# A change to a kernel

A Trainium2 kernel in raw Bass. Each change is traced through the code before it is run; then its result is given, and at the end why.

## The inputs

From the reference program:

~~~python
kernel_name = 'mk_macaron_d1_jaxref_r4_82e7c3'
_drawn_inputs = setup_inputs
def setup_inputs(seed: int=0):
    np.random.seed(seed)
    _w = jnp.asarray
    def _L0_attn_setup():
        import jax, jax.numpy as jnp
        import numpy as np
        B, L, E, H = (1, 1024, 256, 16)
        D = E // H
        EPS = 1e-06
        key = jax.random.key(seed)
        k1, k2, k3 = jax.random.split(key, 3)
        x = jax.random.normal(k1, (B, L, E), dtype=jnp.float32)
        qkv_w = jax.random.normal(k2, (E, 3 * E), dtype=jnp.float32) / np.sqrt(E)
        qkv_b = jnp.zeros((3 * E,), dtype=jnp.float32)
        out_w = jax.random.normal(k3, (E, E), dtype=jnp.float32) / np.sqrt(E)
        out_b = jnp.zeros((E,), dtype=jnp.float32)
        return {'x': x, 'qkv_w': qkv_w, 'qkv_b': qkv_b, 'out_w': out_w, 'out_b': out_b}
    _L0_attn_in = _L0_attn_setup()
    def _L0_ffn_setup():
        import jax, jax.numpy as jnp
        import numpy as np
        DIM = 256
        HIDDEN = 768
        SCALE = 1.0 / 127.0
        def _dequant(w_int, dtype):
            return w_int.astype(dtype) * jnp.asarray(SCALE, dtype)
        key = jax.random.key(seed)
        k_x, k_g, k_u, k_d = jax.random.split(key, 4)
        x = jax.random.normal(k_x, (4, 512, DIM), dtype=jnp.float32)
        w_gate = jax.random.randint(k_g, (HIDDEN, DIM), -127, 128, dtype=jnp.int32)
        w_up = jax.random.randint(k_u, (HIDDEN, DIM), -127, 128, dtype=jnp.int32)
        w_down = jax.random.randint(k_d, (DIM, HIDDEN), -127, 128, dtype=jnp.int32)
        return {'x': x, 'w_gate': w_gate, 'w_up': w_up, 'w_down': w_down}
    _L0_ffn_in = _L0_ffn_setup()
    _d = {'L0_attn_x': _L0_attn_in['x'], 'L0_attn_qkv_w': _L0_attn_in['qkv_w'], 'L0_attn_qkv_b': _L0_attn_in['qkv_b'], 'L0_attn_out_w': _L0_attn_in['out_w'], 'L0_attn_out_b': _L0_attn_in['out_b'], 'L0_ffn_w_gate': _L0_ffn_in['w_gate'], 'L0_ffn_w_up': _L0_ffn_in['w_up'], 'L0_ffn_w_down': _L0_ffn_in['w_down']}
    _x0 = _d['L0_attn_x']
    _d['L0_attn_x'] = jax.random.normal(jax.random.fold_in(jax.random.key(seed), 1), (8, 1024, 256), dtype=_x0.dtype)
    del _x0
    return _d
def setup_inputs(seed=0):
    import zlib
    import numpy as np
    out = dict(_drawn_inputs(seed))
    spreads = {'L0_attn_qkv_b': (0.0, 2.0), 'L0_attn_out_b': (0.0, 2.0)}
    factors = {'L0_attn_qkv_w': 24.792, 'L0_attn_out_w': 8.0}
    for name, (base, spread) in spreads.items():
        noise = np.random.default_rng([zlib.crc32(name.encode()), seed]).standard_normal(out[name].shape)
        drawn = base * np.exp(spread * noise) if base else spread * noise
        out[name] = jnp.asarray(drawn.astype(out[name].dtype))
    for name, factor in factors.items():
        out[name] = (out[name] * factor).astype(out[name].dtype)
    return out
~~~

## The kernel

This version passes the check below. Parts that the changes do not touch are left out, as marked.

~~~python
from contextlib import ExitStack
import concourse.bass as bass
from concourse import mybir
FP32 = mybir.dt.float32
FP16 = mybir.dt.float16
I32 = mybir.dt.int32
ALU = mybir.AluOpType
ACT = mybir.ActivationFunctionType
AX = mybir.AxisListType
P = 128
B, L, E, H = 8, 1024, 256, 16
D = E // H
F = 768
HALF = L // 2
T = HALF // P
KE = E // P
KF = F // P
LN_EPS = 1e-5
DEN_EPS = 1e-6
W_SCALE = 1.0 / 127.0
XN_UP = 1024.0
H_UP = 0.5
W_UP = 1024.0
O_UP = 4.0
LIMITS = ((128.0, 0.0), (128.0, 0.0), (128.0, 0.0), (16.0, 2.0 ** -6), (16.0, 2.0 ** -6), (4096.0, 0.0))
NL = len(LIMITS)
BIG = 0
TR = 4
DOWN = 6
NUM = 6
STATE = 7
LAG = 2
NS = 2 * KF
N_LN = 6
N_GU = 4 * KF
N_DN = 8
N_CH = 2 * T
N_PROJ = 8
N_VP = 4
def build(nc, x, w_gate, w_up, w_down, w_qkv, b_cols, b_v, w_out, b_out, out):
    x_t = x.rearrange("b (h t p) e -> b h p t e", h=2, p=P)
    out_t = out.rearrange("b (h t p) e -> b h p t e", h=2, p=P)
    with ExitStack() as ctx:
        def sb(name, shape, dt=FP32):
            return ctx.enter_context(nc.sbuf_tensor(name, shape, dt))
        def sem(name):
            return ctx.enter_context(nc.semaphore(name))
        ps = ctx.enter_context(nc.psum_tensor("ps", [P, 8, 512], FP32))
        wg = sb("wg", [P, KE, F])
        wu = sb("wu", [P, KE, F])
        wd = sb("wd", [P, KF, E])
        wqkv = sb("wqkv", [P, KE, 3 * E])
        wo = sb("wo", [P, KE, E])
        bqk = sb("bqk", [P, 4])
        minus_bqk = sb("minus_bqk", [P, 4])
        bv_row = sb("bv_row", [1, E])
        bo_row = sb("bo_row", [1, E])
        bv = sb("bv", [P, E])
        bo = sb("bo", [P, E])
        ident = sb("ident", [P, P])
        ident16 = sb("ident16", [P, P], FP16)
        causal = sb("causal", [P, P])
        same_head = sb("same_head", [P, P])
        parity = sb("parity", [P, 2])
        ones = sb("ones", [P, HALF])
        minus_half = sb("minus_half", [P, T])
        den_eps = sb("den_eps", [P, 1])
        wg16 = sb("wg16", [P, KE, F], FP16)
        wu16 = sb("wu16", [P, KE, F], FP16)
        wd16 = sb("wd16", [P, KF, E], FP16)
# ... lines 71 to 100 left out
        elu_m = sb("elu_m", [P, 2, HALF])
# ... lines 102 to 123 left out
        ffn_w_ready = sem("ffn_w_ready")
        consts_ready = sem("consts_ready")
        setup_steps = sem("setup_steps")
        bias_rows_done = sem("bias_rows_done")
        bias_ready = sem("bias_ready")
        limits_ready = sem("limits_ready")
        absmax_ready = sem("absmax_ready")
        check_steps = sem("check_steps")
        branch_ready = sem("branch_ready")
        att_hi_done = sem("att_hi_done")
        ffn_w16_ready = sem("ffn_w16_ready")
        split_ready = sem("split_ready")
        x_loaded = [sem("x_loaded_a"), sem("x_loaded_b")]
        x_stored = [sem("x_stored_a"), sem("x_stored_b")]
        stats_done = sem("stats_done")
        sums_done = sem("sums_done")
        mean_done = sem("mean_done")
        var_ready = sem("var_ready")
        rstd_ready = sem("rstd_ready")
        xn_ready = sem("xn_ready")
# ... lines 144 to 153 left out
        o_hi_done = sem("o_hi_done")
        o_lo_done = sem("o_lo_done")
        dn_done = sem("dn_done")
        res_done = sem("res_done")
        xb_done = sem("xb_done")
        vp_done = sem("vp_done")
        v_done = sem("v_done")
        proj_done = sem("proj_done")
        relu_done = sem("relu_done")
        elu_done = sem("elu_done")
        kq_done = sem("kq_done")
        kt_done = sem("kt_done")
        ktok_done = sem("ktok_done")
        qz_done = sem("qz_done")
        kcum_done = sem("kcum_done")
        z_done = sem("z_done")
        den_done = sem("den_done")
        den_copied = sem("den_copied")
        rden_done = sem("rden_done")
# ... lines 173 to 181 left out
        def either(eng, program):
            eng.wait_ge(branch_ready, 1)
            split = eng.value_load(use_split[0:1, 0:1], min_val=0, max_val=1)
            with eng.If(split == 0):
                program(False)
            with eng.Else():
                program(True)
        def v_heads(t, f):
            return v_tok[:, t, f * 8:f * 8 + 8, 0:D]
        def v_padded(t, h):
            flat = v_tok[:, t].rearrange("p h d -> p (h d)")
            at = 2 * D * h - D * (h % 2)
            return flat[:, at:at + 2 * D]
        @block.sync
        def _(sp):
            def load_ffn(i, dst, src):
                sp.dma_start(dst[:, :, :].bitcast(I32),
                             src.rearrange("(k p) n -> p k n", p=P)).then_inc(ffn_w_loaded[i], 16)
            sp.dma_start(xin[:, 0], x_t[0, 0]).then_inc(x_loaded[0], 16)
            load_ffn(0, wg, w_gate)
            sp.dma_start(bqk[:, :], b_cols).then_inc(biases_loaded, 16)
            sp.dma_start(bv_row[:, :], b_v).then_inc(biases_loaded, 16)
            sp.dma_start(bo_row[:, :], b_out).then_inc(biases_loaded, 16)
# ... lines 205 to 224 left out
        def _(pool):
# ... lines 226 to 236 left out
            nc.gpsimd.affine_select(out=heads, in_=heads, compare_op=ALU.is_ge, fill=0.0,
                                    base=0, pattern=[[-D, P // D], [0, D]], channel_multiplier=1).then_inc(consts_ready, 1)
            pool.wait_ge(consts_ready, 2)
            nc.gpsimd.affine_select(out=heads, in_=heads, compare_op=ALU.is_ge, fill=0.0,
                                    base=D - 1, pattern=[[D, P // D], [0, D]], channel_multiplier=-1).then_inc(consts_ready, 1)
            def pow_rstd(at):
                pool.wait_ge(var_ready, at)
                nc.gpsimd.tensor_tensor(rstd[:, :], var_eps[:, :], minus_half[:, :], ALU.pow).then_inc(rstd_ready, 1)
            def add_b_out(b, h):
                pool.wait_ge(res_done, b * N_DN + (2 * h + 2 + 2))
                nc.gpsimd.tensor_tensor(xb[:, h], xr[:, h], bo[:, :].unsqueeze(1).broadcast_to([P, T, E]),
                                        ALU.add).then_inc(xb_done, 1)
            def attention_in(b, h):
                for f in range(KE):
                    pool.wait_ge(kq_done, b * N_PROJ + (4 * h + f + 1 + 2))
                    for v in range(2):
                        last = nc.gpsimd.tensor_tensor(qz[:, f, v, :], qT[:, f, :],
                                                       parity[:, v:v + 1].broadcast_to([P, HALF]), ALU.mult)
                    last.then_inc(qz_done, 1)
                for f in range(KE):
                    pool.wait_ge(kcum_done, b * 4 + (2 * h + f + 1))
                    nc.gpsimd.tensor_tensor(z[:, f, :], qT[:, f, :], kcum[:, h, f, :], ALU.mult).then_inc(z_done, 1)
            def lo_of_h(split, b, ffn, tiles):
                if split:
                    for s in tiles:
                        pool.wait_ge(h_hi_done, b * N_GU + (NS * ffn + s + 1))
                        nc.gpsimd.tensor_tensor(hT16[:, s // KF, s % KF, 1, :], h32[:, s % 2, :],
                                                hT16[:, s // KF, s % KF, 0, :], ALU.subtract).then_inc(h_lo_done, 1)
            def lo_of_o(split, b, h, chunks):
                if split:
                    for c in chunks:
                        tok = slice(c * P, c * P + P)
                        pool.wait_ge(o_hi_done, b * N_CH + (T * h + c + 1))
                        nc.gpsimd.tensor_tensor(oT16[:, :, 1, tok], o32[:, :, tok], oT16[:, :, 0, tok],
                                                ALU.subtract).then_inc(o_lo_done, 1)
            def program(split):
                with pool.Fori(0, B) as b:
                    ln = b * N_LN
                    lo_of_h(split, b, 0, range(1))
                    pow_rstd(ln + 2)
                    lo_of_h(split, b, 0, range(1, 8))
                    pow_rstd(ln + 3)
                    lo_of_h(split, b, 0, range(8, NS))
                    attention_in(b, 0)
                    pow_rstd(ln + 4)
                    add_b_out(b, 0)
                    lo_of_o(split, b, 0, range(1))
                    add_b_out(b, 1)
                    lo_of_o(split, b, 0, range(1, T))
                    attention_in(b, 1)
                    pow_rstd(ln + 5)
                    lo_of_o(split, b, 1, range(T))
                    lo_of_h(split, b, 1, range(2))
                    pow_rstd(ln + 6)
                    lo_of_h(split, b, 1, range(2, 5))
                    pow_rstd(ln + 7)
                    lo_of_h(split, b, 1, range(5, NS))
            pow_rstd(1)
            for i, (w, w16) in enumerate(((wg, wg16), (wu, wu16), (wd, wd16))):
                pool.wait_ge(ffn_w_ready, i + 1)
                nc.gpsimd.tensor_scalar(w16[:, :, :], w[:, :, :], LIMITS[i][0], -LIMITS[i][0], ALU.min,
                                        ALU.max).then_inc(ffn_w16_ready, 1)
            pool.wait_ge(limits_ready, 1)
            nc.gpsimd.partition_all_reduce(absmax_all[:, :], absmax[:, :], P,
                                           bass.bass_isa.ReduceOp.max).then_inc(absmax_ready, 1)
            either(pool, program)
        @block.scalar
        def _(act):
            def copy_xt(split, h, at):
                act.wait_ge(xt_done, at)
                if split:
                    nc.scalar.activation(xT16[:, h, :, 0, :], tr16[:, 0], ACT.Copy).then_inc(xt_copied, 1)
                else:
                    nc.scalar.activation(xT[:, h], ps[:, TR:TR + KE, :], ACT.Copy).then_inc(xt_copied, 1)
            def hi_of_xn(split, at):
                if split:
                    act.wait_ge(xn_ready, at)
                    nc.scalar.activation(xn16[:, :, 0, :], xn[:, :, :], ACT.Copy).then_inc(xn_hi_done, 1)
            def hi_of_h(split, b, ffn, s):
                if split:
                    act.wait_ge(h_done, b * N_GU + (NS * ffn + s + 1 + 2))
                    nc.scalar.activation(hT16[:, s // KF, s % KF, 0, :], h32[:, s % 2, :],
                                         ACT.Copy).then_inc(h_hi_done, 1)
            def gate(split, b, ffn, tiles, xn_at=None, copy=None):
                c_gate = W_SCALE / XN_UP
                for s in tiles:
                    n = NS * ffn + s
                    act.wait_ge(gu_done, b * N_GU + (n + 1))
                    act.wait_ge(h_done, b * N_GU + (n - 1 + 2))
                    nc.scalar.activation(silu[:, s % 2, :], ps[:, BIG + 2 * (s % 2), :], ACT.Silu,
                                         scale=c_gate).then_inc(silu_done, 1)
                    if s == tiles[-1] and xn_at is not None:
                        hi_of_xn(split, xn_at)
                    if s == tiles[-1] and copy is not None:
                        copy_xt(split, *copy)
                    hi_of_h(split, b, ffn, s)
            def attention(split, b, h, next_h, next_ln):
                c_att = 1.0 / (XN_UP * (W_UP if split else 1.0))
                for j in range(4):
                    bias = bqk[:, j:j + 1]
                    minus_bias = minus_bqk[:, j:j + 1]
                    act.wait_ge(proj_done, b * N_PROJ + (4 * h + j + 1))
                    act.wait_ge(kq_done, b * N_PROJ + (4 * h + j - 1 + 2))
                    nc.scalar.activation(elu_m[:, j % 2, :], ps[:, BIG + j, :], ACT.Relu, bias=minus_bias,
                                         scale=-c_att).then_inc(relu_done, 1)
                    nc.scalar.activation(elu_r[:, j % 2, :], ps[:, BIG + j, :], ACT.Relu, bias=bias, scale=c_att)
                    act.wait_ge(relu_done, b * N_PROJ + (4 * h + j + 1))
                    nc.scalar.activation(elu_e[:, j % 2, :], elu_m[:, j % 2, :], ACT.Exp,
                                         scale=-1.0).then_inc(elu_done, 1)
                for i in range(2):
                    act.wait_ge(kt_done, b * N_VP + (2 * h + i + 1))
                    nc.scalar.activation(k_tok[:, 2 * i:2 * i + 2, :],
                                         ps[:, TR + i, :].rearrange("p (t e) -> p t e", t=2),
                                         ACT.Copy).then_inc(ktok_done, 1)
                act.wait_ge(den_done, b * 2 + (h + 1))
                nc.scalar.activation(den[:, :, :], ps[:, TR:TR + KE, :], ACT.Identity,
                                     bias=den_eps[:, 0:1]).then_inc(den_copied, 1)
                hi_of_xn(split, next_ln)
                for c in range(T):
                    if c == 2:
                        copy_xt(split, next_h, next_ln)
                    if split:
                        tok = slice(c * P, c * P + P)
                        act.wait_ge(o_done, b * N_CH + (T * h + c + 1))
                        nc.scalar.activation(oT16[:, :, 0, tok], o32[:, :, tok], ACT.Copy).then_inc(o_hi_done, 1)
            def program(split):
                copy_xt(split, 0, 1)
                if split:
                    for w, w16 in ((wqkv, wqkv16), (wo, wo16)):
                        nc.scalar.activation(w16[:, :, 0, :], w[:, :, :], ACT.Copy, scale=W_UP).then_inc(att_hi_done, 1)
                with act.Fori(0, B) as b:
                    ln = b * N_LN
                    gate(split, b, 0, range(3), xn_at=ln + 2)
                    gate(split, b, 0, range(3, 5))
                    copy_xt(split, 1, ln + 2)
                    gate(split, b, 0, range(5, 10), xn_at=ln + 3)
                    gate(split, b, 0, range(10, NS), copy=(0, ln + 3))
                    nc.scalar.activation(spare_exp[:, 0:1], den_eps[:, 0:1], ACT.Exp)
                    attention(split, b, 0, 1, ln + 4)
                    attention(split, b, 1, 0, ln + 5)
                    gate(split, b, 1, range(4), xn_at=ln + 6)
                    gate(split, b, 1, range(4, 6), copy=(1, ln + 6))
                    gate(split, b, 1, range(6, 9), xn_at=ln + 7)
                    gate(split, b, 1, range(9, NS))
                    copy_xt(split, 0, ln + 7)
            def float32_of(i, w):
                act.wait_ge(ffn_w_loaded[i], 16)
                nc.scalar.activation(w[:, :, :], w[:, :, :].bitcast(I32), ACT.Copy).then_inc(ffn_w_ready, 1)
            float32_of(0, wg)
            float32_of(1, wu)
            hi_of_xn(True, 1)
            float32_of(2, wd)
            either(act, program)
        @block.vector
        def _(dve):
            def lo_of_attention_weights():
                for i, (w, w16) in enumerate(((wqkv, wqkv16), (wo, wo16))):
                    dve.wait_ge(att_hi_done, i + 1)
                    last = nc.vector.scalar_tensor_tensor(out=w16[:, :, 1, :], in0=w[:, :, :], scalar=W_UP,
                                                          in1=w16[:, :, 0, :], op0=ALU.mult, op1=ALU.subtract)
                last.then_inc(split_ready, 1)
            def ln_stats(src, at, load=None):
                up = XN_UP
                if load is not None:
                    dve.wait_ge(*load)
                for t in range(T):
                    last = nc.vector.bn_stats(stats[:, t, :], src[:, t, :])
                last.then_inc(stats_done, 1)
                dve.wait_ge(stats_done, at)
                mean_e, dev_e, mean_o, dev_o = (stats[:, :, i] for i in (1, 2, 4, 5))
                nc.vector.tensor_tensor(mean2[:, :], mean_e, mean_o, ALU.add)
                nc.vector.tensor_tensor(gap[:, :], mean_e, mean_o, ALU.subtract)
                nc.vector.scalar_tensor_tensor(out=dev[:, :], in0=dev_e, scalar=E * LN_EPS, in1=dev_o,
                                               op0=ALU.add, op1=ALU.add).then_inc(sums_done, 1)
                dve.wait_ge(sums_done, at)
                nc.vector.tensor_scalar(mean[:, :], mean2[:, :], 0.5, None, ALU.mult)
                nc.vector.scalar_tensor_tensor(out=gap2[:, :], in0=gap[:, :], scalar=0.25 / (up * up), in1=gap[:, :],
                                               op0=ALU.mult, op1=ALU.mult).then_inc(mean_done, 1)
                dve.wait_ge(mean_done, at)
                nc.vector.scalar_tensor_tensor(out=var_eps[:, :], in0=dev[:, :], scalar=1.0 / (E * up * up), in1=gap2[:, :],
                                               op0=ALU.mult, op1=ALU.add).then_inc(var_ready, 1)
            def ln_apply(src, at, before=None):
                dve.wait_ge(rstd_ready, at)
                if before is not None:
                    dve.wait_ge(xt_done, before)
                for t in range(T):
                    last = nc.vector.tensor_scalar(xn[:, t, :], src[:, t, :], mean[:, t:t + 1],
                                                   rstd[:, t:t + 1], ALU.subtract, ALU.mult)
                last.then_inc(xn_ready, 1)
            def lo_of_xn(split, at):
                if split:
                    dve.wait_ge(xn_hi_done, at)
                    nc.vector.tensor_tensor(xn16[:, :, 1, :], xn[:, :, :], xn16[:, :, 0, :],
                                            ALU.subtract).then_inc(xn_lo_done, 1)
            def lo_of_xt(split, h, at):
                if split:
                    dve.wait_ge(xt_done, at)
                    nc.vector.tensor_copy(xT16[:, h, :, 1, :], tr16[:, 1]).then_inc(xt_lo_done, 1)
            def gate_times_up(split, b, ffn, tiles):
                c_up = W_SCALE * (H_UP if split else 1.0) / XN_UP
                for s in tiles:
                    n = NS * ffn + s
                    dve.wait_ge(silu_done, b * N_GU + (n + 1))
                    if split:
                        dve.wait_ge(h_lo_done, b * N_GU + (n - 1 + 2))
                    nc.vector.scalar_tensor_tensor(out=h32[:, s % 2, :] if split else hT[:, s // KF, s % KF, :],
                                                   in0=ps[:, BIG + 2 * (s % 2) + 1, :],
                                                   scalar=c_up, in1=silu[:, s % 2, :],
                                                   op0=ALU.mult, op1=ALU.mult).then_inc(h_done, 1)
            def residual(split, b, ffn, h):
                c_down = 0.5 * W_SCALE / (H_UP if split else 1.0)
                if ffn == 0:
                    dve.wait_ge(x_stored[h], b * 16 + 16)
                for i in range(2):
                    src = (xr if ffn else xin)[:, h, 2 * i:2 * i + 2, :]
                    dve.wait_ge(dn_done, b * N_DN + (4 * ffn + 2 * h + i + 1))
                    nc.vector.scalar_tensor_tensor(out=xr[:, h, 2 * i:2 * i + 2, :],
                                                   in0=ps[:, DOWN + i, :].rearrange("p (t e) -> p t e", t=2),
                                                   scalar=c_down, in1=src,
                                                   op0=ALU.mult, op1=ALU.add).then_inc(res_done, 1)
            def q_or_k(b, h, tiles):
                for j in tiles:
                    dst = (qT, kT)[j // 2][:, j % 2, :]
                    dve.wait_ge(elu_done, b * N_PROJ + (4 * h + j + 1))
                    nc.vector.tensor_tensor(dst, elu_e[:, j % 2, :], elu_r[:, j % 2, :], ALU.add).then_inc(kq_done, 1)
            def v_bank(split, b, h, i):
                c_att = 1.0 / (XN_UP * (W_UP if split else 1.0))
                dve.wait_ge(vp_done, b * N_VP + (2 * h + i + 1))
                for t in (2 * i, 2 * i + 1):
                    last = nc.vector.scalar_tensor_tensor(
                        out=v_tok[:, t, :, 0:D],
                        in0=ps[:, TR + i, (t % 2) * E:(t % 2) * E + E].rearrange("p (h d) -> p h d", d=D),
                        scalar=c_att, in1=bv[:, :].rearrange("p (h d) -> p h d", d=D),
                        op0=ALU.mult, op1=ALU.add)
                last.then_inc(v_done, 1)
            def k_and_v(split, b, h):
                q_or_k(b, h, range(2, 3))
                v_bank(split, b, h, 0)
                q_or_k(b, h, range(3, 4))
                v_bank(split, b, h, 1)
            def scan(b, h):
                for f in range(KE):
                    dve.wait_ge(kq_done, b * N_PROJ + (4 * h + 2 + f + 1 + 2))
                    if h:
                        dve.wait_ge(kcum_done, b * 4 + (f + 1))
                    nc.vector.tensor_tensor_scan(kcum[:, h, f, :], ones[:, :], kT[:, f, :],
                                                 kcum[:, 0, f, HALF - 1:HALF] if h else 0.0,
                                                 ALU.mult, ALU.add).then_inc(kcum_done, 1)
            def attention_chunks(split, b, h, ln, next_h):
                o = o32 if split else oT
                for c in range(T):
                    n = T * h + c
                    for i in range(2):
                        dve.wait_ge(s_done, b * 2 * N_CH + (2 * n + i + 1))
                        nc.vector.tensor_tensor(
                            scores[:, 2 * i:2 * i + 2].rearrange("p g f v q -> p (g f v) q"),
                            ps[:, BIG + 2 * i:BIG + 2 * i + 2, :].rearrange("p g (x q) -> p (g x) q", q=P),
                            causal[:, :].unsqueeze(1).broadcast_to([P, 8, P]), ALU.mult).then_inc(masked, 1)
                    if n < N_CH - 1:
                        dve.wait_ge(ku_done, b * (N_CH - 1) + (n + 1))
                        nc.vector.tensor_tensor(state[:, :, :],
                                                ps[:, STATE, 0:KE * P].rearrange("p (f e) -> p f e", f=KE),
                                                same_head[:, :].unsqueeze(1).broadcast_to([P, KE, P]),
                                                ALU.mult).then_inc(state_done, 1)
                    tok = slice(c * P, c * P + P)
                    if c == 0:
                        ln_apply(xr[:, next_h], ln, ln - 1)
                        dve.wait_ge(den_copied, b * 2 + (h + 1))
                    if c == 1:
                        lo_of_xn(split, ln)
                    if c == 2:
                        lo_of_xt(split, next_h, ln)
                    nc.vector.reciprocal(rden[:, :, tok], den[:, :, tok]).then_inc(rden_done, 1)
                    dve.wait_ge(rden_done, b * N_CH + (n + 1))
                    dve.wait_ge(pv_done, b * N_CH + (n + 1))
                    nc.vector.scalar_tensor_tensor(out=o[:, :, tok],
                                                   in0=ps[:, NUM, 0:KE * P].rearrange("p (f q) -> p f q", f=KE),
                                                   scalar=O_UP if split else 1.0, in1=rden[:, :, tok],
                                                   op0=ALU.mult, op1=ALU.mult).then_inc(o_done, 1)
                if h:
                    nc.vector.memset(state[:, :, :], 0.0).then_inc(state_done, 1)
            def attention_residual(split, b, h):
                c_op = 1.0 / (O_UP * W_UP) if split else 1.0
                dve.wait_ge(xb_done, b * 2 + (h + 1))
                for i in range(2):
                    dve.wait_ge(op_done, b * N_VP + (2 * h + i + 1))
                    nc.vector.scalar_tensor_tensor(out=xr[:, h, 2 * i:2 * i + 2, :],
                                                   in0=ps[:, TR + i, :].rearrange("p (t e) -> p t e", t=2),
                                                   scalar=c_op, in1=xb[:, h, 2 * i:2 * i + 2, :],
                                                   op0=ALU.mult, op1=ALU.add).then_inc(res2_done, 1)
            def own_residual(b, ffn, h):
                dve.wait_ge(res_done, b * N_DN + (4 * ffn + 2 * h + 2 + 2))
            nc.vector.memset(ones[:, :], 1.0).then_inc(setup_steps, 1)
            nc.vector.memset(state[:, :, :], 0.0).then_inc(state_done, 1)
# ... lines 531 to 544 left out
            def largest(i, w):
                return nc.vector.tensor_reduce(absmax[:, i:i + 1], w, AX.XY if i < NL - 1 else AX.X, ALU.max,
                                               apply_absolute_value=True)
            dve.wait_ge(ffn_w_ready, 1)
            largest(0, wg[:, :, :])
            dve.wait_ge(biases_loaded, 16 * 3)
            nc.vector.tensor_scalar(minus_bqk[:, :], bqk[:, :], -1.0, None, ALU.mult)
            dve.wait_ge(bias_rows_done, 1)
            nc.vector.tensor_copy(bv[:, :], ps[:, TR, 0:E])
            nc.vector.tensor_copy(bo[:, :], ps[:, TR, E:2 * E]).then_inc(bias_ready, 1)
            ln_apply(xin[:, 0], 1)
            dve.wait_ge(ffn_w_ready, 2)
            largest(1, wu[:, :, :])
            lo_of_xn(True, 1)
            dve.wait_ge(bias_ready, 1)
            largest(NL - 1, bv[:, :])
            dve.wait_ge(ffn_w_ready, 3)
            largest(2, wd[:, :, :])
            dve.wait_ge(att_w_loaded[0], 16)
            largest(3, wqkv[:, :, :])
            dve.wait_ge(att_w_loaded[1], 16)
            last = largest(4, wo[:, :, :])
            last.then_inc(limits_ready, 1)
            dve.wait_ge(absmax_ready, 1)
            nc.vector.tensor_tensor(below[:, :], absmax_all[0:1, :], upper[:, :], ALU.is_le)
            nc.vector.tensor_tensor(above[:, :], absmax_all[0:1, :], lower[:, :], ALU.is_ge).then_inc(check_steps, 1)
            dve.wait_ge(check_steps, 1)
            nc.vector.tensor_tensor(within[:, :], below[:, :], above[:, :], ALU.mult).then_inc(check_steps, 1)
            dve.wait_ge(check_steps, 2)
            nc.vector.tensor_reduce(all_within[:, :], within[:, :], AX.X, ALU.min).then_inc(check_steps, 1)
            dve.wait_ge(check_steps, 3)
            nc.vector.tensor_copy(use_split[:, :], all_within[:, :]).then_inc(branch_ready, 1)
            def program(split):
                lo_of_xt(split, 0, 1)
                if split:
                    lo_of_attention_weights()
                with dve.Fori(0, B) as b:
                    ln = b * N_LN
                    gate_times_up(split, b, 0, range(1))
                    ln_stats(xin[:, 1], ln + 2, (x_loaded[1], b * 16 + 16))
                    gate_times_up(split, b, 0, range(1, 2))
                    ln_apply(xin[:, 1], ln + 2, ln + 1)
                    gate_times_up(split, b, 0, range(2, 3))
                    lo_of_xn(split, ln + 2)
                    gate_times_up(split, b, 0, range(3, 5))
                    lo_of_xt(split, 1, ln + 2)
                    gate_times_up(split, b, 0, range(5, 8))
                    residual(split, b, 0, 0)
                    own_residual(b, 0, 0)
                    ln_stats(xr[:, 0], ln + 3)
                    gate_times_up(split, b, 0, range(8, 9))
                    ln_apply(xr[:, 0], ln + 3, ln + 2)
                    gate_times_up(split, b, 0, range(9, 10))
                    lo_of_xn(split, ln + 3)
                    gate_times_up(split, b, 0, range(10, NS))
                    lo_of_xt(split, 0, ln + 3)
                    q_or_k(b, 0, range(2))
                    residual(split, b, 0, 1)
                    k_and_v(split, b, 0)
                    scan(b, 0)
                    own_residual(b, 0, 1)
                    ln_stats(xr[:, 1], ln + 4)
                    attention_chunks(split, b, 0, ln + 4, 1)
                    q_or_k(b, 1, range(2))
                    attention_residual(split, b, 0)
                    k_and_v(split, b, 1)
                    scan(b, 1)
                    dve.wait_ge(res2_done, b * 4 + 2)
                    ln_stats(xr[:, 0], ln + 5)
                    attention_chunks(split, b, 1, ln + 5, 0)
                    gate_times_up(split, b, 1, range(2))
                    attention_residual(split, b, 1)
                    dve.wait_ge(res2_done, b * 4 + 4)
                    ln_stats(xr[:, 1], ln + 6)
                    gate_times_up(split, b, 1, range(2, 3))
                    ln_apply(xr[:, 1], ln + 6, ln + 5)
                    gate_times_up(split, b, 1, range(3, 4))
                    lo_of_xn(split, ln + 6)
                    gate_times_up(split, b, 1, range(4, 6))
                    lo_of_xt(split, 1, ln + 6)
                    ln_stats(xin[:, 0], ln + 7, (x_loaded[0], b * 16 + 32))
                    gate_times_up(split, b, 1, range(6, 7))
                    ln_apply(xin[:, 0], ln + 7, ln + 6)
                    gate_times_up(split, b, 1, range(7, 8))
                    residual(split, b, 1, 0)
                    gate_times_up(split, b, 1, range(8, 9))
                    lo_of_xn(split, ln + 7)
                    gate_times_up(split, b, 1, range(9, NS))
                    lo_of_xt(split, 0, ln + 7)
                    residual(split, b, 1, 1)
            either(dve, program)
        @block.tensor
        def _(pe):
            HI, LO = 0, 1
            def product(dst, terms):
                for i, (stationary, moving) in enumerate(terms):
                    last = nc.tensor.matmul(dst, stationary, moving, start=(i == 0), stop=(i == len(terms) - 1))
                return last
            def transpose_xn(split, at):
                if split:
                    pe.wait_ge(xn_lo_done, at)
                    for r in (HI, LO):
                        for f in range(KE):
                            for t in range(T):
                                last = nc.tensor.transpose(tr16[:, r, f, t * P:t * P + P],
                                                           xn16[:, t, r, f * P:f * P + P], ident16[:, :])
                else:
                    pe.wait_ge(xn_ready, at)
                    for f in range(KE):
                        for t in range(T):
                            last = nc.tensor.transpose(ps[:, TR + f, t * P:t * P + P],
                                                       xn[:, t, f * P:f * P + P], ident[:, :])
                last.then_inc(xt_done, 1)
            def wait_xt(split, at):
                pe.wait_ge(xt_copied, at)
                if split:
                    pe.wait_ge(xt_lo_done, at)
            def gate_up(split, b, ffn, s):
                h, m = divmod(s, KF)
                pe.wait_ge(h_done, b * N_GU + (NS * ffn + s - 1 + 2))
                cols = slice(m * P, m * P + P)
                for j in range(2):
                    if split:
                        w = (wg16, wu16)[j]
                        terms = [(w[:, k, cols], xT16[:, h, k, r, :]) for k in range(KE) for r in (HI, LO)]
                    else:
                        w = (wg, wu)[j]
                        terms = [(w[:, k, cols], xT[:, h, k, :]) for k in range(KE)]
                    last = product(ps[:, BIG + 2 * (s % 2) + j, :], terms)
                last.then_inc(gu_done, 1)
            def down(split, b, ffn, s):
                h, k = divmod(s, KF)
                pe.wait_ge(h_lo_done if split else h_done, b * N_GU + (NS * ffn + s + 1 + 2))
                for i in range(2):
                    if k == 0:
                        pe.wait_ge(res_done, b * N_DN + (4 * ffn + 2 * h + i - 1 + 2))
                    for t in (2 * i, 2 * i + 1):
                        tok = slice(t * P, t * P + P)
                        dst = ps[:, DOWN + i, (t % 2) * E:(t % 2) * E + E]
                        parts = [hT16[:, h, k, r, tok] for r in (HI, LO)] if split else [hT[:, h, k, tok]]
                        for r, part in enumerate(parts):
                            last = nc.tensor.matmul(dst, part, (wd16 if split else wd)[:, k, :],
                                                    start=(k == 0 and r == 0 and t % 2 == 0), stop=(k == KF - 1),
                                                    skip_group_check=True)
                    if k == KF - 1:
                        last.then_inc(dn_done, 1)
            pairs = ((HI, HI), (HI, LO), (LO, HI))
            def q_or_k(split, h, j):
                col = j * P
                if split:
                    terms = [(wqkv16[:, k, s, col:col + P], xT16[:, h, k, r, :])
                             for k in range(KE) for s, r in pairs]
                else:
                    terms = [(wqkv[:, k, col:col + P], xT[:, h, k, :]) for k in range(KE)]
                product(ps[:, BIG + j, :], terms).then_inc(proj_done, 1)
            def q_or_k_after_ffn(split, b):
                for j in range(4):
                    if j % 2 == 0:
                        pe.wait_ge(h_done, b * N_GU + (NS - LAG + j // 2 + 1 + 2))
                    q_or_k(split, 0, j)
                    if j == 0:
                        down(split, b, 0, NS - 1)
            def v_and_k(split, b, h):
                for i in range(2):
# ... lines 709 to 716 left out
                    last.then_inc(vp_done, 1)
                pe.wait_ge(kq_done, b * N_PROJ + (4 * h + 4 + 2))
                for i in range(2):
                    pe.wait_ge(v_done, b * N_VP + (2 * h + i + 1))
                    for t in (2 * i, 2 * i + 1):
                        for f in range(KE):
# ... lines 723 to 725 left out
            def chunks(split, b, h, next_ln):
                pe.wait_ge(qz_done, b * 4 + (2 * h + 2))
                for c in range(T):
                    n = T * h + c
# ... lines 730 to 739 left out
                    if n == 0:
                        pe.wait_ge(res_done, b * N_DN + (4 + 2))
                    else:
                        pe.wait_ge(o_done, b * N_CH + n)
                    for f in range(KE):
                        nc.tensor.matmul(ps[:, NUM, f * P:f * P + P], state[:, f, :], qT[:, f, tok],
                                         start=(f == 0), stop=False, skip_group_check=True)
                    if c == 0:
                        pe.wait_ge(ktok_done, b * N_VP + (2 * h + 2))
                    if n < N_CH - 1:
                        for f in range(KE):
# ... lines 751 to 754 left out
                    if c == 0:
                        pe.wait_ge(z_done, b * 4 + (2 * h + 2))
                        for f in range(KE):
                            last = nc.tensor.matmul(ps[:, TR + f, :], same_head[:, :], z[:, f, :],
                                                    start=True, stop=True)
                        last.then_inc(den_done, 1)
                    if c == 2:
                        pe.wait_ge(den_copied, b * 2 + (h + 1))
                        transpose_xn(split, next_ln)
                    for i in range(2):
                        pe.wait_ge(masked, b * 2 * N_CH + (2 * n + i + 1))
                        for g in (2 * i, 2 * i + 1):
                            for f in range(KE):
# ... lines 768 to 773 left out
            def output(split, b, h):
                for i in range(2):
                    for t in (2 * i, 2 * i + 1):
                        tok = slice(t * P, t * P + P)
                        pe.wait_ge(o_lo_done if split else o_done, b * N_CH + (T * h + t + 1))
                        if split:
                            terms = [(oT16[:, f, s, tok], wo16[:, f, r, :]) for f in range(KE) for s, r in pairs]
                        else:
                            terms = [(oT[:, f, tok], wo[:, f, :]) for f in range(KE)]
                        last = product(ps[:, TR + i, (t % 2) * E:(t % 2) * E + E], terms)
                    last.then_inc(op_done, 1)
            pe.wait_ge(biases_loaded, 16 * 3)
            pe.wait_ge(setup_steps, 1)
            nc.tensor.matmul(ps[:, TR, 0:E], ones[0:1, 0:P], bv_row[:, :], start=True, stop=True)
            nc.tensor.matmul(ps[:, TR, E:2 * E], ones[0:1, 0:P], bo_row[:, :], start=True,
                             stop=True).then_inc(bias_rows_done, 1)
            def program(split):
                if split:
                    pe.wait_ge(ffn_w16_ready, 3)
                transpose_xn(split, 1)
                with pe.Fori(0, B) as b:
                    ln = b * N_LN
                    wait_xt(split, ln + 1)
                    for s in range(NS):
                        if s == KF:
                            wait_xt(split, ln + 2)
                        gate_up(split, b, 0, s)
                        if s == 4:
                            transpose_xn(split, ln + 2)
                        if s >= LAG:
                            down(split, b, 0, s - LAG)
                    transpose_xn(split, ln + 3)
                    down(split, b, 0, NS - 2)
                    wait_xt(split, ln + 3)
                    if split:
                        pe.wait_ge(split_ready, 1)
                    q_or_k_after_ffn(split, b)
                    v_and_k(split, b, 0)
                    chunks(split, b, 0, ln + 4)
                    wait_xt(split, ln + 4)
                    q_or_k(split, 1, 0)
                    q_or_k(split, 1, 1)
                    output(split, b, 0)
                    q_or_k(split, 1, 2)
                    q_or_k(split, 1, 3)
                    pe.wait_ge(res2_done, b * 4 + 2)
                    v_and_k(split, b, 1)
                    chunks(split, b, 1, ln + 5)
                    wait_xt(split, ln + 5)
                    for s in range(NS):
                        if s == KF:
                            wait_xt(split, ln + 6)
                        gate_up(split, b, 1, s)
                        if s == 1:
                            output(split, b, 1)
                        if s == 5:
                            transpose_xn(split, ln + 6)
                        if s >= LAG:
                            down(split, b, 1, s - LAG)
                    down(split, b, 1, NS - 2)
                    transpose_xn(split, ln + 7)
                    down(split, b, 1, NS - 1)
            either(pe, program)
_OUT = ((B, L, E), "float32")
def kernel(**inputs):
# ... lines 839 to 842 left out
    bias = a["L0_attn_qkv_b"]
# ... lines 844 to 856 left out
    args = [nc.dram_tensor(k, v.shape, mybir.dt.from_np(v.dtype), kind="ExternalInput").ap()
            for k, v in arrays.items()]
    args.append(nc.dram_tensor("out", _OUT[0], mybir.dt.from_np(np.dtype(_OUT[1])), kind="ExternalOutput").ap())
# ... lines 860 to 863 left out
~~~

## The check

Each version is built for the chip and then run in the instruction-level simulator with its race detector on. The run must end, and the outputs must be finite and agree with the reference within bounds. A version can fail by a data race, a semaphore race, a deadlock, NaN or inf, wrong values, a read of memory that it has not written, or a refusal by the build. The simulator fills memory that was never written with NaN and refuses most reads of bytes that still belong to an earlier tile.

## Change 1, to the kernel above

~~~diff
--- before.py
+++ after.py
@@ -53,6 +53,7 @@
         wo = sb("wo", [P, KE, E])
         bqk = sb("bqk", [P, 4])
         minus_bqk = sb("minus_bqk", [P, 4])
+        bqk_up = sb("bqk_up", [P, 4])
         bv_row = sb("bv_row", [1, E])
         bo_row = sb("bo_row", [1, E])
         bv = sb("bv", [P, E])
@@ -130,8 +131,10 @@
         absmax_ready = sem("absmax_ready")
         check_steps = sem("check_steps")
         branch_ready = sem("branch_ready")
+        bqk_up_ready = sem("bqk_up_ready")
         att_hi_done = sem("att_hi_done")
-        ffn_w16_ready = sem("ffn_w16_ready")
+        wg16_ready = sem("wg16_ready")
+        wd16_ready = sem("wd16_ready")
         split_ready = sem("split_ready")
         x_loaded = [sem("x_loaded_a"), sem("x_loaded_b")]
         x_stored = [sem("x_stored_a"), sem("x_stored_b")]
@@ -160,6 +163,7 @@
         v_done = sem("v_done")
         proj_done = sem("proj_done")
         relu_done = sem("relu_done")
+        min_done = sem("min_done")
         elu_done = sem("elu_done")
         kq_done = sem("kq_done")
         kt_done = sem("kt_done")
@@ -288,14 +292,13 @@
                     lo_of_o(split, b, 1, range(T))
                     lo_of_h(split, b, 1, range(2))
                     pow_rstd(ln + 6)
-                    lo_of_h(split, b, 1, range(2, 5))
+                    lo_of_h(split, b, 1, range(2, 8))
                     pow_rstd(ln + 7)
-                    lo_of_h(split, b, 1, range(5, NS))
+                    lo_of_h(split, b, 1, range(8, NS))
             pow_rstd(1)
-            for i, (w, w16) in enumerate(((wg, wg16), (wu, wu16), (wd, wd16))):
-                pool.wait_ge(ffn_w_ready, i + 1)
-                nc.gpsimd.tensor_scalar(w16[:, :, :], w[:, :, :], LIMITS[i][0], -LIMITS[i][0], ALU.min,
-                                        ALU.max).then_inc(ffn_w16_ready, 1)
+            pool.wait_ge(ffn_w_ready, 1)
+            nc.gpsimd.tensor_scalar(wg16[:, :, :], wg[:, :, :], LIMITS[0][0], -LIMITS[0][0], ALU.min,
+                                    ALU.max).then_inc(wg16_ready, 1)
             pool.wait_ge(limits_ready, 1)
             nc.gpsimd.partition_all_reduce(absmax_all[:, :], absmax[:, :], P,
                                            bass.bass_isa.ReduceOp.max).then_inc(absmax_ready, 1)
@@ -337,12 +340,13 @@
                     minus_bias = minus_bqk[:, j:j + 1]
                     act.wait_ge(proj_done, b * N_PROJ + (4 * h + j + 1))
                     act.wait_ge(kq_done, b * N_PROJ + (4 * h + j - 1 + 2))
-                    nc.scalar.activation(elu_m[:, j % 2, :], ps[:, BIG + j, :], ACT.Relu, bias=minus_bias,
-                                         scale=-c_att).then_inc(relu_done, 1)
+                    if j % 2 == 0:
+                        nc.scalar.activation(elu_m[:, 0, :], ps[:, BIG + j, :], ACT.Relu, bias=minus_bias,
+                                             scale=-c_att).then_inc(relu_done, 1)
                     nc.scalar.activation(elu_r[:, j % 2, :], ps[:, BIG + j, :], ACT.Relu, bias=bias, scale=c_att)
-                    act.wait_ge(relu_done, b * N_PROJ + (4 * h + j + 1))
+                    act.wait_ge(min_done if j % 2 else relu_done, b * 4 + (2 * h + j // 2 + 1))
                     nc.scalar.activation(elu_e[:, j % 2, :], elu_m[:, j % 2, :], ACT.Exp,
-                                         scale=-1.0).then_inc(elu_done, 1)
+                                         scale=c_att if j % 2 else -1.0).then_inc(elu_done, 1)
                 for i in range(2):
                     act.wait_ge(kt_done, b * N_VP + (2 * h + i + 1))
                     nc.scalar.activation(k_tok[:, 2 * i:2 * i + 2, :],
@@ -376,8 +380,8 @@
                     attention(split, b, 1, 0, ln + 5)
                     gate(split, b, 1, range(4), xn_at=ln + 6)
                     gate(split, b, 1, range(4, 6), copy=(1, ln + 6))
-                    gate(split, b, 1, range(6, 9), xn_at=ln + 7)
-                    gate(split, b, 1, range(9, NS))
+                    gate(split, b, 1, range(6, 10), xn_at=ln + 7)
+                    gate(split, b, 1, range(10, NS))
                     copy_xt(split, 0, ln + 7)
             def float32_of(i, w):
                 act.wait_ge(ffn_w_loaded[i], 16)
@@ -454,6 +458,10 @@
                                                    in0=ps[:, DOWN + i, :].rearrange("p (t e) -> p t e", t=2),
                                                    scalar=c_down, in1=src,
                                                    op0=ALU.mult, op1=ALU.add).then_inc(res_done, 1)
+            def min_of(b, h, j):
+                dve.wait_ge(proj_done, b * N_PROJ + (4 * h + j + 1))
+                nc.vector.tensor_scalar(elu_m[:, 1, :], ps[:, BIG + j, :], bqk_up[:, j:j + 1], 0.0,
+                                        ALU.add, ALU.min).then_inc(min_done, 1)
             def q_or_k(b, h, tiles):
                 for j in tiles:
                     dst = (qT, kT)[j // 2][:, j % 2, :]
@@ -470,6 +478,7 @@
                         op0=ALU.mult, op1=ALU.add)
                 last.then_inc(v_done, 1)
             def k_and_v(split, b, h):
+                min_of(b, h, 3)
                 q_or_k(b, h, range(2, 3))
                 v_bank(split, b, h, 0)
                 q_or_k(b, h, range(3, 4))
@@ -555,6 +564,7 @@
             ln_apply(xin[:, 0], 1)
             dve.wait_ge(ffn_w_ready, 2)
             largest(1, wu[:, :, :])
+            nc.vector.tensor_scalar(wu16[:, :, :], wu[:, :, :], LIMITS[1][0], -LIMITS[1][0], ALU.min, ALU.max)
             lo_of_xn(True, 1)
             dve.wait_ge(bias_ready, 1)
             largest(NL - 1, bv[:, :])
@@ -575,8 +585,12 @@
             dve.wait_ge(check_steps, 3)
             nc.vector.tensor_copy(use_split[:, :], all_within[:, :]).then_inc(branch_ready, 1)
             def program(split):
+                nc.vector.tensor_scalar(bqk_up[:, :], bqk[:, :], XN_UP * (W_UP if split else 1.0), None,
+                                        ALU.mult).then_inc(bqk_up_ready, 1)
+                dve.wait_ge(bqk_up_ready, 1)
                 lo_of_xt(split, 0, 1)
                 if split:
+                    nc.vector.tensor_copy(wd16[:, :, :], wd[:, :, :]).then_inc(wd16_ready, 1)
                     lo_of_attention_weights()
                 with dve.Fori(0, B) as b:
                     ln = b * N_LN
@@ -598,14 +612,18 @@
                     lo_of_xn(split, ln + 3)
                     gate_times_up(split, b, 0, range(10, NS))
                     lo_of_xt(split, 0, ln + 3)
-                    q_or_k(b, 0, range(2))
+                    q_or_k(b, 0, range(1))
+                    min_of(b, 0, 1)
                     residual(split, b, 0, 1)
+                    q_or_k(b, 0, range(1, 2))
                     k_and_v(split, b, 0)
                     scan(b, 0)
                     own_residual(b, 0, 1)
                     ln_stats(xr[:, 1], ln + 4)
                     attention_chunks(split, b, 0, ln + 4, 1)
-                    q_or_k(b, 1, range(2))
+                    q_or_k(b, 1, range(1))
+                    min_of(b, 1, 1)
+                    q_or_k(b, 1, range(1, 2))
                     attention_residual(split, b, 0)
                     k_and_v(split, b, 1)
                     scan(b, 1)
@@ -622,14 +640,14 @@
                     lo_of_xn(split, ln + 6)
                     gate_times_up(split, b, 1, range(4, 6))
                     lo_of_xt(split, 1, ln + 6)
+                    gate_times_up(split, b, 1, range(6, 8))
+                    residual(split, b, 1, 0)
                     ln_stats(xin[:, 0], ln + 7, (x_loaded[0], b * 16 + 32))
-                    gate_times_up(split, b, 1, range(6, 7))
+                    gate_times_up(split, b, 1, range(8, 9))
                     ln_apply(xin[:, 0], ln + 7, ln + 6)
-                    gate_times_up(split, b, 1, range(7, 8))
-                    residual(split, b, 1, 0)
-                    gate_times_up(split, b, 1, range(8, 9))
+                    gate_times_up(split, b, 1, range(9, 10))
                     lo_of_xn(split, ln + 7)
-                    gate_times_up(split, b, 1, range(9, NS))
+                    gate_times_up(split, b, 1, range(10, NS))
                     lo_of_xt(split, 0, ln + 7)
                     residual(split, b, 1, 1)
             either(dve, program)
@@ -674,6 +692,8 @@
                 last.then_inc(gu_done, 1)
             def down(split, b, ffn, s):
                 h, k = divmod(s, KF)
+                if split and ffn == 0 and s == 0:
+                    pe.wait_ge(wd16_ready, 1)
                 pe.wait_ge(h_lo_done if split else h_done, b * N_GU + (NS * ffn + s + 1 + 2))
                 for i in range(2):
                     if k == 0:
@@ -789,7 +809,7 @@
                              stop=True).then_inc(bias_rows_done, 1)
             def program(split):
                 if split:
-                    pe.wait_ge(ffn_w16_ready, 3)
+                    pe.wait_ge(wg16_ready, 1)
                 transpose_xn(split, 1)
                 with pe.Fori(0, B) as b:
                     ln = b * N_LN
~~~

### Trace

1. The diff in order.
 - New SBUF tile `bqk_up` [P,4].
 - New semaphores `bqk_up_ready`, `min_done`, `wg16_ready`, `wd16_ready`. `ffn_w16_ready` goes.
 - Pool: `lo_of_h` in ffn 1 is split at 8 instead of 5. Only `wg16` is cast there.
 - ACT attention: `elu_m` is written for even j only. Odd j waits on `min_done` and uses Exp scale `c_att`. The gate ranges become 6..9 and 10..11.
 - DVE: `min_of` reads bank BIG+j and writes `elu_m[:,1]`. `wu16` is cast in the prelude, `wd16` and `bqk_up` in `program`. The `q_or_k` calls are split, and the late ffn 1 schedule is reordered.
 - PE: waits on `wd16_ready` at the first `down` and on `wg16_ready` at the start.

2. Space and names. `bqk_up` holds 16 bytes per partition, so growth is small; the total cannot be formed because tiles are left out. Net three more semaphores, against the 256 on the core, of which some are reserved. No printed line still uses `ffn_w16_ready`. The partly omitted parts (chunks, v_and_k, kernel) are not guessed at.

3. Does PE read `wu16` before DVE has written it? The old wait was `ffn_w16_ready, 3`; the new one covers only `wg16`. DVE issues the `wu16` cast, then `lo_of_xn(True, 1)` with `.then_inc(xn_lo_done, 1)`. PE in split form runs `transpose_xn(split, 1)`, which waits `xn_lo_done` 1, before any `gate_up`. The Trainium skill's VectorE page says that the next op, behind the DRAIN, does not start until the pipe empties, except that a next op that is not held starts earlier, and it warns that the DRAIN is no visibility fence for a same-engine read-after-write. Here the reader is PE, behind a later instruction's completion increment. That later instruction also follows `dve.wait_ge(xn_hi_done, 1)`. The write is ahead of every read.

4. `wu` as source: `ffn_w_ready` 2 is waited just before `largest(1, ...)`, so ACT's conversion is complete. The clamp is +-128 on integers within 127, exact in FP16.

5. `wd16`: DVE copies after `ffn_w_ready` 3 was waited in the prelude, with its own increment. PE waits `wd16_ready` 1 at s == 0 of ffn 0, which is emitted inside the loop; the value stays 1, so trips 1..7 pass at once. Dropping the clamp is harmless, since split is taken only if absmax is at most 128. Before this copy DVE waits `xt_done` 1, which PE gives after `wg16_ready` and `xn_lo_done`; neither depends on `wd16`. No cycle.

6. `bqk_up`: read from `bqk`, whose load was waited by `biases_loaded` 48. It is followed by `wait_ge(bqk_up_ready, 1)`, closing the same-engine scalar hazard. Only one branch runs, so the count is 1.

7. Values. Odd j: m = min(ps + b·up, 0) with up = XN_UP·W_UP (or XN_UP), and 1/up = `c_att`. Exp(c_att·m) = exp(min(x+b, 0)). The old form was exp(-relu(-(x+b))). They are equal. `min_of` takes one PSUM input, a [P,1] FP32 scalar and an immediate, and writes SBUF FP32: legal.

8. Counts. `relu_done` rises at j = 0 and 2: two per h, four per b. Waits are `b*4 + 2h + j//2 + 1`: h=0 gives 1, 2; h=1 gives 3, 4; b=7,h=1,j=2 gives 32, which is 8·4. `min_done` rises for j = 1 and 3, with the same values. Each has one incrementing engine in program order.

9. Is `elu_m[:,1]` overwritten under ACT's Exp? `min_of(b,h,3)` follows `q_or_k` of tile 1, which waited `elu_done` for j=1. `min_of(b,1,1)` follows all of h=0. In the next batch the same holds. Closed by `elu_done`.

10. Deadlock in the ELU part. ACT j=1 waits `min_done` 1. DVE reaches it after `q_or_k` tile 0, needing only `elu_done` 1 and `proj_done` 2. ACT j=3 waits `kq_done` 4h+2+2; the waits elsewhere show a base of 2 for `kq_done`, so this means two tiles, which DVE has finished before `min_of(3)`. `residual(b,0,1)` now sits between; it needs `down(NS-1)`, issued after PE's j=0. For h=1, `attention_residual` needs `output(b,0)`, which PE issues after j=1 without needing kq. All advance.

11. Bank BIG+j reuse: PE overwrites these banks in chunks, after `v_and_k` waits `kq_done` for all four tiles. DVE's min precedes its own `q_or_k` increment for that tile. No write meets the read.

12. Two readers of one bank. For odd j, ACT runs `elu_r` Relu on BIG+j after `proj_done`, and DVE runs `min_of` on the same BIG+j after the same `proj_done`. b=0,h=0,j=1: ACT follows Exp j=0; DVE follows `elu_done` 1 and tile 0's add. Nothing orders these reads; both cover all 128 partitions of bank 1. The Trainium skill's PSUM page says that on hardware any two engines on one bank and quadrant collide, reads against reads included. No bytes are changed, so this is not a conflict over data, and a race detector may treat only pairs with a write as faults. The printed code does not say which rule this one applies. It stays open as the main risk; the same occurs at j=3.

13. Late ffn 1, split form. DVE: gates 6, 7, `residual(b,1,0)`, stats ln+7, gate 8, apply, gate 9, `lo_of_xn`, gates 10, 11.
 - Gates 6, 7 need `h_lo_done` through tile 5; Pool now does tiles 2..7 before pow ln+7.
 - `residual` needs `down(5)`, issued after `gate_up(7)`, which needs h tiles through 5. Available.
 - `down(6)` waits `res_done` base 2 plus 5, given by that residual before gate 8.
 - Pow ln+7 waits `var_ready`, after gate 7, when Pool can already finish tile 7.
 - ACT at s=9 issues silu, then waits `xn_ready` ln+7; DVE's apply precedes gate 9 and needs only rstd and `xt_done` ln+6 from PE s=5.
 - DVE gate 10 needs lo of tile 8; ACT's hi of 8 came before silu 9. Flows.

14. In the unsplit form the same order holds with the hi and lo waits absent. `x_loaded[0]` is waited later than before at the same value b*16+32. `mean`, `var_eps` and `rstd` for ln+7 follow the apply of ln+6. `xr[:,0]` is read by DVE stats earlier and by Pool's `add_b_out` before `res2_done`. `res_done` order is unchanged.

15. Weighing. Counts, values, buffers and waits close. The riskiest new access is the unordered pair of reads of bank BIG+1 and BIG+3 by ACT and DVE; its data is protected from any write by `proj_done` and `kq_done`, but not from a bank rule that counts reads. If such a rule is applied, the failure is a bank conflict (B). Otherwise nothing fails. The forecast is a pass, with that reservation.

Verdict before the run: it passes the check (chance of passing: 64 in 100).

### Result

The version failed with a data race.

~~~text
PsumBankConflict: PSUM bank conflict (core 0): Activation READ(ps) and the earlier DVE READ(ps) both use PSUM bank 1, partitions 0-31, and nothing orders them: the earlier instruction is DVE instruction #111 and engine Activation is only synchronized with DVE instructions through #109.
Prior Instruction I-1762 : DVE TensorScalarPtr wait:S[proj_done]>=R[DVE_tmp_1707] out=[dt.float32@elu_m_set+512:[[1024, 128], [1, 512]]] in=[dt.float32@ps_set+512:[[4096, 128], [1, 512]], dt.float32@bqk_up_set+1:[[4, 128], [1, 1]], 0] op0=AluOpType.add reverse0=False op1=AluOpType.min reverse1=False apply_transpose=False is_tensor_scalar_addr=False is_scalar_tensor_tensor=False is_tensor_tensor_scan=False negate_second_output=False  update:S[min_done]++1
Current Instruction I-827 : ACT Activation wait:S[kq_done]>=R[Activation_tmp_823] out=[dt.float32@elu_r_set+512:[[1024, 128], [1, 512]]] in=[dt.float32@ps_set+512:[[4096, 128], [1, 512]], dt.float32@bqk_set+1:[[4, 128], [1, 1]], 0.00000095367431640625, 0] func=ActivationFunctionType.Relu 
~~~

## Trying a fix

Step 12 found it: I-1762 is `min_of` for j = 1 (DVE #111), I-827 the `elu_r` Relu, which knows DVE only through #109; both read bank 1. A repair must order the pair: ACT's odd-j `min_done` wait belongs before that Relu, which covers bank 3 too.

~~~diff
--- before.py
+++ after.py
@@ -344,6 +344,9 @@
                         nc.scalar.activation(elu_m[:, 0, :], ps[:, BIG + j, :], ACT.Relu, bias=minus_bias,
                                              scale=-c_att).then_inc(relu_done, 1)
+                    if j % 2:
+                        act.wait_ge(min_done, b * 4 + (2 * h + j // 2 + 1))
                     nc.scalar.activation(elu_r[:, j % 2, :], ps[:, BIG + j, :], ACT.Relu, bias=bias, scale=c_att)
-                    act.wait_ge(min_done if j % 2 else relu_done, b * 4 + (2 * h + j // 2 + 1))
+                    if j % 2 == 0:
+                        act.wait_ge(relu_done, b * 4 + (2 * h + j // 2 + 1))
                     nc.scalar.activation(elu_e[:, j % 2, :], elu_m[:, j % 2, :], ACT.Exp,
                                          scale=c_att if j % 2 else -1.0).then_inc(elu_done, 1)
~~~

For odd j, `min_of` now completes its bank read before ACT starts the `elu_r` Relu. DVE's next read of that bank follows `elu_done`, the add and PE's chunk work. The wait values are unchanged, and `min_of` needs nothing from ACT's odd tile, so no cycle arises. Even tiles keep their `relu_done` wait. The remaining risk is a second fault hidden by the first, in the reordered ffn 1 schedule or the moved weight casts; their waits close on paper. Chance of passing: 88 in 100.

The patched version passed the check.

The patched version passes, so the run confirms that the missing order was the fault, and the check finds no second one; it was not run on a chip. The patch cures it for banks 1 and 3 and gives up the overlap of `min_of` with the odd `elu_r` Relu. The forecast's "needs nothing from ACT's odd tile" holds for `min_of`'s own tile: at j = 3 it follows the `elu_done` of j = 1.

## Why change 1 failed

The deciding rule is in the message and in the Trainium skill's PSUM page: two engines on one bank and quadrant collide, reads against reads included. Before the change ScalarE made both readings of the bank, for `elu_m` and for `elu_r`, so the two readings were not by two engines.

That page says that a collision gives status 1004 and mostly wrong data for readers, so a run on the chip could give wrong outputs when the two reads overlap.

The trace in hindsight. Step 12 found the exact pair and the absent order, then went wrong in weighing it. It said "No bytes are changed, so this is not a conflict over data, and a race detector may treat only pairs with a write as faults". That was assumed. The page that it had just cited counts reads against reads, and also says that colliding readers mostly get wrong data. The statement of the check does not mention bank conflicts, so it gave no ground for either reading. The page was available before the run, together with `act.wait_ge(min_done if j % 2 else relu_done, ...)` standing after `elu_r`.

Step 15 rightly said that the reads are protected from any write but not from a bank rule that counts reads, yet it still forecast a pass. The order was missing on every schedule, so it outranked the counts that closed.

Step 8 counts correctly: the `min_done` waits run 1, 2 for h=0 and 3, 4 for h=1 in the first batch. The patched version keeps those values and only moves the wait.

To carry over. When a change moves one of two reads of a PSUM bank to another engine, check that a semaphore orders the two reads, because ScalarE and VectorE reading the same bank and quadrant at once collide even with no write.
